# A change to a kernel

A Trainium2 kernel in raw Bass for eight cores. Each change is traced through the code before it is run; then its result is given, and at the end why.

## The inputs

From the reference program:

~~~python
kernel_name = 'mk_seq_postln_d1_jaxref_1024_c9778b'
def setup_inputs(seed: int = 0):
    np.random.seed(seed)
    _w = jnp.asarray
    def _L0_attn_setup():
        import jax, jax.numpy as jnp
        import numpy as np
        HEADS = 16
        DIM_HEAD = 64
        WINDOW = 128
        LOOK_BACKWARD = 1
        LOOK_FORWARD = 0
        THETA = 10000.0
        PAD_VALUE = -1
        def look_around(x, backward, forward, pad_value, axis):
            w = x.shape[axis]
            size = backward + forward + 1
            pads = [(0, 0)] * x.ndim
            pads[axis] = (backward, forward)
            p = jnp.pad(x, pads, constant_values=pad_value)
            segs = [jax.lax.slice_in_dim(p, s, s + w, axis=axis) for s in range(size)]
            return jnp.concatenate(segs, axis=axis + 1)
        def rotate_half(t):
            t1, t2 = jnp.split(t, 2, axis=-1)
            return jnp.concatenate([-t2, t1], axis=-1)
        key = jax.random.key(seed)
        k1, k2, k3 = jax.random.split(key, 3)
        dim = 1024
        x = jax.random.normal(k1, (4, 4096, dim), dtype=jnp.float32)
        W_qkv = jax.random.normal(k2, (dim, 3 * HEADS * DIM_HEAD), dtype=jnp.float32) * dim ** (-0.5)
        W_out = jax.random.normal(k3, (HEADS * DIM_HEAD, dim), dtype=jnp.float32) * (HEADS * DIM_HEAD) ** (-0.5)
        return {'x': x, 'W_qkv': W_qkv, 'W_out': W_out}
    _L0_attn_in = _L0_attn_setup()
    def _L0_ffn_setup():
        import jax, jax.numpy as jnp
        import numpy as np
        DIM = 1024
        HIDDEN = 3072
        SCALE = 1.0 / 127.0
        def _dequant(w_int, dtype):
            return w_int.astype(dtype) * jnp.asarray(SCALE, dtype)
        key = jax.random.key(seed)
        k_x, k_g, k_u, k_d = jax.random.split(key, 4)
        x = jax.random.normal(k_x, (4, 2048, DIM), dtype=jnp.float32)
        w_gate = jax.random.randint(k_g, (HIDDEN, DIM), -127, 128, dtype=jnp.int32)
        w_up = jax.random.randint(k_u, (HIDDEN, DIM), -127, 128, dtype=jnp.int32)
        w_down = jax.random.randint(k_d, (DIM, HIDDEN), -127, 128, dtype=jnp.int32)
        return {'x': x, 'w_gate': w_gate, 'w_up': w_up, 'w_down': w_down}
    _L0_ffn_in = _L0_ffn_setup()
    _d = {
        "L0_attn_x": _L0_attn_in["x"],
        "L0_attn_W_qkv": _L0_attn_in["W_qkv"],
        "L0_attn_W_out": _L0_attn_in["W_out"],
        "L0_ffn_w_gate": _L0_ffn_in["w_gate"],
        "L0_ffn_w_up": _L0_ffn_in["w_up"],
        "L0_ffn_w_down": _L0_ffn_in["w_down"],
    }
    _x0 = _d["L0_attn_x"]
    _d["L0_attn_x"] = jax.random.normal(jax.random.fold_in(jax.random.key(seed), 1), (16, 2048, 1024), dtype=_x0.dtype)
    del _x0
    return _d
~~~

## The kernel

This version passes the check below. Parts that the changes do not touch are left out, as marked.

~~~python
import numpy as np
import ml_dtypes
import concourse.bass as bass
import concourse.mybir as mybir
from concourse.bass_utils import run_bass_kernel_spmd
from contextlib import ExitStack
F32 = mybir.dt.float32
F16 = mybir.dt.float16
BF16 = mybir.dt.bfloat16
I32 = mybir.dt.int32
AF = mybir.ActivationFunctionType
ALU = mybir.AluOpType
NCORES = 8
B, S, D = 16, 2048, 1024
H, DH, WS = 16, 64, 128
HID = 3072
SEQ_PER_CORE = B // NCORES
TOK = SEQ_PER_CORE * S
TILE = 512
NT = TOK // TILE
TPS = NT // SEQ_PER_CORE
WPT = TILE // WS
DC = D // 128
HC = HID // 128
NPAIR = 8
NQKV = 24
LEAD = 7
ORDER = [0, 1, 2, 16, 17, 18, 19] + list(range(3, 16)) + [20, 21, 22, 23]
PLACE = {g: k for k, g in enumerate(ORDER)}
SLOT = {(22 * k) // 16: ORDER[LEAD + k] for k in range(NQKV - LEAD)}
SLOT_1 = {hc: 10 + hc for hc in range(6)}
SLOT_1.update({8 + 2 * k: 16 + k for k in range(8)})
AMONG_0 = {0: [(0, 10), (0, 11)], 1: [(0, 12)], 2: [(0, 13)], 3: [(0, 14), (0, 15)], 5: [(1, 0)], 6: [(1, 1)], 7: [(1, 2)]}
FREE_1 = [2, 2, 7, 8, 9, 10, 13, 14]
THETA = 10000.0
ESHIFT = 5.0
EPS = 1e-5
WD_AFTER = {hc: (2 * hc, 2 * hc + 2) for hc in range(12)}
QKV_BANK = [0, 1, 2, 3] + [(4, 6, 7, 5)[i % 4] for i in range(20)]
QKV_BANK_1 = [6, 7, 6, 0, 4, 0, 4, 0, 4] + [(6, 7, 5, 4)[i % 4] for i in range(15)]
QK_BANK_0 = [4, 5, 6, 7, 4, 5, 6, 7] + [6, 7] * 4
V_BANKS_0 = [4, 5, 6, 7, 0, 1, 2, 3]
D_BANK = [6, 7, 6, 7, 6, 7, 6, 7]
O_BANK = [[7, 6], [7, 6], [7, 6], [6, 7]]
def bank_of(t, i):
    if t == 0:
        return QK_BANK_0[i]
    return QKV_BANK_1[i] if t == 1 else QKV_BANK[PLACE[i]]
def gu_bank(t, hc):
    if t == NT - 1 and hc >= 2:
        return 6 if hc == 2 else 2 * ((hc - 1) % 2)
    return 2 * (hc % 2)
def slot_of(t):
    return SLOT if t else SLOT_1
def unit_of(t, u):
    if t == 0:
        return 2 * (u // 2 % 2) + u % 2, u // 4
    return u // 4, u % 4
# ... lines 59 to 82 left out
def build_core_program():
    nc = bass.Bass("TRN2", target_bir_lowering=False)
    x_fm = nc.dram_tensor("x_fm", [SEQ_PER_CORE, D, S], F32, kind="ExternalInput").ap()
    x_tm = nc.dram_tensor("x_tm", [SEQ_PER_CORE, S, D], F32, kind="ExternalInput").ap()
    wqk_d = nc.dram_tensor("wqk_d", [16, 128, 1024], F32, kind="ExternalInput").ap()
    wv_d = nc.dram_tensor("wv_d", [8, 128, 1024], F32, kind="ExternalInput").ap()
    wo_d = nc.dram_tensor("wo_d", [8, 128, 1024], F32, kind="ExternalInput").ap()
    wgu_d = nc.dram_tensor("wgu_d", [HC, 128, 2048], I32, kind="ExternalInput").ap()
    wd_d = nc.dram_tensor("wd_d", [HC, 128, 1024], I32, kind="ExternalInput").ap()
    out_tm = nc.dram_tensor("out_tm", [SEQ_PER_CORE, S, D], F32, kind="ExternalOutput").ap()
    cst = {k: nc.inline_tensor(v, "c_" + k).ap() for k, v in _host_tables().items()}
    with ExitStack() as top:
        sb = lambda name, shape, dt: top.enter_context(nc.sbuf_tensor(name, shape, dt))
# ... lines 96 to 101 left out
        wo = sb("wo", [128, 8 * 1024], F16)
        wd = sb("wd", [128, HC * 1024], BF16)
# ... lines 104 to 106 left out
        x16 = sb("x16", [128, DC * TILE], F16)
# ... lines 108 to 112 left out
        pt = [sb(f"pt{i}", [128, 1024], F16) for i in range(2)]
# ... lines 114 to 116 left out
        r1 = sb("r1", [128, 1024], F16)
# ... lines 118 to 127 left out
        ps = lambda name, shape: top.enter_context(nc.psum_tensor(name, shape, F32))
# ... lines 129 to 131 left out
        def bank(b):
            if b < 4:
                return sc[:, b * 512:(b + 1) * 512]
            if b < 6:
                return pvb[:, (b - 4) * 512:(b - 3) * 512]
            return dn[:, (b - 6) * 512:(b - 5) * 512]
        names = ["const", "tab", "ones", "x16a", "x16b", "wo", "wd", "xt0_ld2", "xt0_ld3",
                 "qk_mm", "v_mm", "s_mm", "pv_mm", "t_mm", "o_mm", "ty_mm", "g_mm", "u_mm", "d_mm",
                 "qk_ev", "v_ev", "exp", "t_ev", "ty_ev", "silu", "ln1", "rstd1", "ln2", "rstd2",
                 "rope_c", "rope_s", "rope", "mask", "rec", "nrm", "r1", "bn1", "ag1", "y", "h",
                 "r2", "bn2", "ag2", "fin", "carry"]
        names += [f"{n}{i}" for n in ("gu_ld", "qk_ld") for i in range(3)]
        names += [f"{n}{i}" for n in ("rot", "xt_ld", "out_st") for i in range(2)]
# ... lines 145 to 148 left out
        G = {n: top.enter_context(nc.semaphore("s_" + n)) for n in names}
        gu_ld = [G[f"gu_ld{i}"] for i in range(3)]
# ... lines 151 to 156 left out
        g0_ld = [G[f"g0_ld{i}"] for i in range(12)]
        wv_ld = [G[f"wv{i}"] for i in range(DC)]
        rot0 = [G[f"rot0_{i}"] for i in range(8)]
        h16 = h_sb.ap().bitcast(F16)
        q0_home = [h16[:, i * 1024:(i + 1) * 1024] for i in range(12)]
        q0_home += [gu[i // 2].ap().bitcast(F16)[:, (i % 2) * 1024:(i % 2 + 1) * 1024] for i in range(4)]
        g0_home = [wd[:, i * 2048:(i + 1) * 2048] for i in range(12)]
        spare = [y_tm.ap().bitcast(F16)[:, i * 1024:(i + 1) * 1024] for i in range(4)]
        spare += [y_fm.ap().bitcast(F16)[:, i * 1024:(i + 1) * 1024] for i in range(4)]
        spare += [r2[i // 2].ap().bitcast(F16)[:, (i % 2) * 1024:(i % 2 + 1) * 1024] for i in range(4)]
        def raw_of(t, j):
            if t == 0 and j >= 2:
                return spare[2 * j - 4]
            return spare[2 * j + 4] if t == 1 and j in (2, 3) else qraw[j % 2].ap()
        def rot_of(t, j):
            if t == 0 and j >= 2:
                return spare[2 * j - 3]
            return spare[2 * j + 5] if t == 1 and j in (2, 3) else rotb[j % 2].ap()
        def rot_done(t, j):
            if t == 0:
                return rot0[j], 64
            if t == 1:
                return (rot0[j], 128) if j in (2, 3) else (rot[j % 2], 64 * (1 if j < 2 else j // 2))
            return rot[j % 2], 64 * (3 + 4 * (t - 2) + j // 2 + 1)
        wd16 = wd.ap().bitcast(F16)
        attn0 = [wd16[:, (20 + i) * 1024:(21 + i) * 1024] for i in range(WPT)]
        pt_of = lambda t, u: wd16[:, (16 + u % 4) * 1024:(17 + u % 4) * 1024] if t == 0 and u % 4 >= 2 else pt[u % 2].ap()
        attn0_w = wd16[:, 20480:24576].rearrange("p (w c) -> p w c", w=WPT)
        gx_home = [x16.ap().bitcast(BF16)[:, i * 2048:(i + 1) * 2048] for i in range(2)]
        gx_home += [wv.ap().bitcast(BF16)[:, i * 2048:(i + 1) * 2048] for i in range(4)]
        xt0 = [gu[2].ap().bitcast(F16)[:, i * 1024:(i + 1) * 1024] for i in range(2)]
        k3 = k_sb.ap().rearrange("p (c n) -> p c n", c=DC)
        q3 = q_sb.ap().rearrange("p (c n) -> p c n", c=DC)
        y3 = y_fm.ap().rearrange("p (c n) -> p c n", c=DC)
# ... lines 191 to 197 left out
        def ty_bank(t, w):
            if t == NT - 1 and w == 2:
                return trbf_last
            return trbf[w] if t else trbf0[w]
# ... lines 202 to 204 left out
        def ring(n):
            return n if n < 24 * (NT - 1) + 9 else n - 6
        def rows_of(t, w):
            c0 = (t % TPS) * TILE + w * 128
            return t // TPS, c0, c0 + 128
        def on_tensor(e):
            def qkv(t, i):
                dst = bank(bank_of(t, i))
                if i == 0 and t:
                    e.wait_ge(G["x16a"], 16 * (t + 1))
                    e.wait_ge(G["x16b"], 16 * (t + 1))
                if t > 1 and PLACE[i] in (5, 6):
                    e.wait_ge(G["r1"], 8 * (t - 1) + PLACE[i] + 2)
                if t == 0:
                    if i < 4:
                        e.wait_ge(G["v_ev"], i + 1)
                    else:
                        e.wait_ge(G["qk_ev"], i - 3 if i < 8 else i - 1)
                elif t == 1 and i < 12:
                    if i in (3, 4):
                        e.wait_ge(G["exp"] if i == 3 else G["nrm"], 15 if i == 3 else 8)
                    elif i < 9:
                        e.wait_ge(G["qk_ev"], 15 + i if i < 3 else 16 + i - 1)
                    elif i < 11:
                        e.wait_ge(G["r1"], i - 2)
                    else:
                        e.wait_ge(G["ty_ev"], 4)
                elif t == 1 or PLACE[i] >= 8:
                    last = i - 4 if t == 1 else ORDER[PLACE[i] - 4]
                    if last < 16:
                        e.wait_ge(G["qk_ev"], 16 * t + last + 1)
                    else:
                        e.wait_ge(G["v_ev"], 8 * t + last - 15)
                if i < 16:
                    if t < 2:
                        wt = q0_home[i]
                        e.wait_ge(q0_ld[i], 16)
                    else:
                        n = 16 * (t - 2) + i
                        wt = qk[n % 3]
                        e.wait_ge(qk_ld[n % 3], 16 * (n // 3 + 1))
                    for dc in range(DC):
                        mm = e.matmul(out=dst, lhsT=wt[:, dc * 128:(dc + 1) * 128],
                                      rhs=x16[:, dc * TILE:(dc + 1) * TILE],
                                      start=(dc == 0), stop=(dc == DC - 1))
                    mm.then_inc(G["qk_mm"], 1)
                else:
                    w, half = (i - 16) // 2, i % 2
                    for dc in range(DC):
                        mm = e.matmul(out=dst, lhsT=x16[:, dc * TILE + w * 128:dc * TILE + (w + 1) * 128],
                                      rhs=wv[:, dc * 1024 + half * 512:dc * 1024 + (half + 1) * 512],
                                      start=(dc == 0), stop=(dc == DC - 1))
                    mm.then_inc(G["v_mm"], 1)
            def first_values():
                for dc in range(DC):
                    if dc == 0:
                        e.wait_ge(G["x16a"], 16)
                    elif dc == 4:
                        e.wait_ge(G["x16b"], 16)
                    e.wait_ge(wv_ld[dc], 16)
                    for b in V_BANKS_0:
# ... lines 266 to 269 left out
                        if dc == DC - 1:
                            mm.then_inc(G["v_mm"], 1)
            def scores(t, u):
                w, g = unit_of(t, u)
# ... lines 274 to 276 left out
                if t == 0 and u >= 2:
                    e.wait_ge(G["exp"], u - 1)
                if u < 2 and t:
                    e.wait_ge(G["h"], 24 * t - 1 + u)
                for pp in range(2):
                    c = 2 * g + pp
                    for blk in range(2):
                        if blk == 0 and w == 0 and t % TPS == 0:
                            continue
                        for sub in range(2):
# ... lines 287 to 289 left out
                            mm = e.matmul(out=sc[:, o0:o0 + 128],
                                          lhsT=k_sb[sub * 64:sub * 64 + 64, k0:k0 + 128],
                                          rhs=q_sb[sub * 64:sub * 64 + 64, q0:q0 + 128],
                                          start=True, stop=True)
                mm.then_inc(G["s_mm"], 1)
            def pv(t, p):
                e.wait_ge(G["mask"], 16 * t + 2 * p + 2)
                for u in (2 * p, 2 * p + 1):
                    w, g = unit_of(t, u)
                    for hh in range(4):
                        hd = 4 * g + hh
                        pc = (hh % 2) * 512 + (hh // 2) * 256
                        o0 = (u % 2) * 512 + hh * 128
                        for blk in range(2):
                            only = w == 0 and t % TPS == 0
                            if blk == 0 and only:
                                continue
                            mm = e.matmul(out=pvb[:, o0:o0 + 65],
                                          lhsT=pt_of(t, u)[:, pc + blk * 128:pc + (blk + 1) * 128],
                                          rhs=v4[:, w + blk, hd, :],
                                          start=(blk == 0 or only), stop=(blk == 1))
                mm.then_inc(G["pv_mm"], 1)
            def down(t, p, c0, c1):
                w, half = p // 2, p % 2
                if p == 0 and c0 == 0:
                    e.wait_ge(G["h"], 24 * (t + 1) - 4)
                    if t == 0:
                        e.wait_ge(G["wd"], 16 * HC)
                if p == 0 and c0 <= HC - 4 < c1:
                    late = True
# ... lines 320 to 328 left out
                if c1 == HC:
                    mm.then_inc(G["d_mm"], 1)
            def d_bank_free(t, p):
                if t == NT:
                    if p >= 2:
                        e.wait_ge(G["r2"], 8 * (t - 1) + p - 1)
                    return
                if p == 2:
                    e.wait_ge(G["r2"], 8 * (t - 1) + 1)
                elif p == 4 or p == 6:
                    e.wait_ge(G["ty_ev"], 4 * t + p // 2 - 1)
                elif p >= 3:
                    e.wait_ge(G["r1"], 8 * t + p - 2)
            def transp(t, w):
                e.wait_ge(G["nrm"], 8 * t + 2 * w + 2 if t else 7 + w // 2)
                src = attn_tm if t else attn0[w]
                dst = tr16_0[w % 2] if t == 0 else tr16
                if t == 0 and w == 0:
                    e.wait_ge(G["exp"], 15)
                for dc in range(DC):
                    mm = e.transpose(out=dst[:, dc * 128:(dc + 1) * 128],
                                     in_=src[:, dc * 128:(dc + 1) * 128], identity=id16[:])
                mm.then_inc(G["t_mm"], 1)
            def outp(t, w):
                e.wait_ge(G["t_ev"], 4 * t + w + 1)
                if t == 0 and w == 0:
                    e.wait_ge(G["wo"], 16 * 8)
                for half in range(2):
                    if t == 0:
                        if w == 0:
                            e.wait_ge(G["qk_ev"], 18 + half)
                        else:
                            e.wait_ge(G["r1"], 2 * w - 1 + half if w < 3 else 6 - half)
                    elif w == 3 and half == 0:
                        e.wait_ge(G["ty_ev"], 4 * t + (w if t < NT - 1 else 2))
                        if t == NT - 1:
                            e.wait_ge(G["r1"], 8 * t + 6)
                    elif t:
                        e.wait_ge(G["r2"], 8 * (t - 1) + (2 * w + 2 + half if w < 3 else 8))
                    for f in range(DC):
                        mm = e.matmul(out=bank(O_BANK[w][half]), lhsT=attn_fm[:, f * 128:(f + 1) * 128],
                                      rhs=wo[:, f * 1024 + half * 512:f * 1024 + (half + 1) * 512],
                                      start=(f == 0), stop=(f == DC - 1))
                    mm.then_inc(G["o_mm"], 1)
            def y_transp(t, w):
                e.wait_ge(G["y"], 4 * t + w + 1)
                if t == 0 and 0 < w < 3:
                    e.wait_ge(G["ty_ev"], w)
                dst = ty_bank(t, w)
                for dc in range(DC):
                    mm = e.transpose(out=dst[:, dc * 128:(dc + 1) * 128],
                                     in_=y_tm[:, w * 1024 + dc * 128:w * 1024 + (dc + 1) * 128],
                                     identity=idbf[:])
                mm.then_inc(G["ty_mm"], 1)
            def gate_up(t, hc, w0=0, w1=WPT):
                n = 24 * t + hc
                b0 = gu_bank(t, hc)
                if hc == 0 or w0:
                    e.wait_ge(G["ty_ev"], 4 * t + w1)
                elif hc >= 2:
                    if t == NT - 1 and hc == 2:
                        e.wait_ge(G["r1"], 8 * t + 8)
                    else:
                        e.wait_ge(G["h"], n - 2 if t == NT - 1 and hc < 5 else n - 1)
                if n < 12:
                    wt = g0_home[n]
                    e.wait_ge(g0_ld[n], 16)
                elif t == NT - 1 and 3 <= hc < 9:
                    wt = gx_home[hc - 3]
                    e.wait_ge(G[f"gx{hc - 3}"], 16)
                else:
                    r = ring(n)
                    wt = gu[r % 3]
                    e.wait_ge(gu_ld[r % 3], 16 * (r // 3 - 3))
                for part in range(2):
                    for dc in range(DC):
                        mm = e.matmul(out=bank(b0 + part)[:, w0 * 128:w1 * 128],
                                      lhsT=wt[:, part * 1024 + dc * 128:part * 1024 + (dc + 1) * 128],
                                      rhs=y_fm[:, dc * TILE + w0 * 128:dc * TILE + w1 * 128],
                                      start=(dc == 0), stop=(dc == DC - 1))
                    if w1 == WPT:
                        mm.then_inc(G["g_mm"] if part == 0 else G["u_mm"], 1)
            e.wait_ge(G["const"], 16 * 4)
            first_values()
            for i in range(10):
# ... lines 414 to 418 left out
                if p:
                    pv(0, p - 1)
                for t, i in AMONG_0.get(p, []):
                    qkv(t, i)
            transp(0, 0)
            pv(0, 7)
            qkv(1, 3)
            outp(0, 0)
            transp(0, 1)
            qkv(1, 4)
            outp(0, 1)
            transp(0, 2)
            y_transp(0, 0)
            qkv(1, 5)
            outp(0, 2)
            transp(0, 3)
            y_transp(0, 1)
            qkv(1, 6)
            outp(0, 3)
            y_transp(0, 2)
            qkv(1, 7)
            qkv(1, 8)
            y_transp(0, 3)
            qkv(1, 9)
            for hc in range(HC):
                gate_up(0, hc)
                if hc in slot_of(0):
                    qkv(1, slot_of(0)[hc])
            for t in range(1, NT + 1):
                prev = t - 1
# ... lines 449 to 511 left out
        def on_scalar(e):
            def qkv_out(t, i):
                src = bank(bank_of(t, i))
                if i < 16:
                    j = i // 2
                    e.wait_ge(G["qk_mm"], 16 * t + i + 1)
                    if i % 2 == 0 and t:
                        e.wait_ge(G["rope"], 8 * t + j - 1 if t > 1 else FREE_1[j])
                    e.copy(out=raw_of(t, j)[:, (i % 2) * 512:(i % 2 + 1) * 512], in_=src).then_inc(G["qk_ev"], 1)
                else:
                    w, half = (i - 16) // 2, i % 2
                    e.wait_ge(G["v_mm"], 8 * t + i - 15)
                    e.copy(out=v4[:, 1 + w, 8 * half:8 * half + 8, 0:64],
                           in_=src.rearrange("p (h c) -> p h c", h=8)).then_inc(G["v_ev"], 1)
            def exp(t, u):
                sb0 = (u % 2) * 1024
                e.wait_ge(G["s_mm"], 16 * t + u + 1)
                if unit_of(t, u)[0] == 0 and t % TPS == 0:
                    e.activation(out=pt_of(t, u).rearrange("p (x c) -> p x c", c=256)[:, :, 128:256],
                                 in_=sc[:, sb0:sb0 + 1024].rearrange("p (x c) -> p x c", c=256)[:, :, 128:256],
                                 func=AF.Exp, bias=consts[:, 0:1],
                                 scale=consts[:, 5:6]).then_inc(G["exp"], 1)
                else:
                    e.activation(out=pt_of(t, u), in_=sc[:, sb0:sb0 + 1024], func=AF.Exp,
                                 bias=consts[:, 0:1], scale=consts[:, 5:6]).then_inc(G["exp"], 1)
            def t_out(t, w):
                e.wait_ge(G["t_mm"], 4 * t + w + 1)
                e.copy(out=attn_fm[:], in_=tr16 if t else tr16_0[w % 2]).then_inc(G["t_ev"], 1)
            def ty_out(t, w):
                e.wait_ge(G["ty_mm"], 4 * t + w + 1)
                e.copy(out=y3[:, :, w * 128:(w + 1) * 128],
                       in_=ty_bank(t, w).rearrange("p (c n) -> p c n", c=DC)).then_inc(G["ty_ev"], 1)
            def rstd_1(t, w):
                n = 4 * t + w
                e.wait_ge(G["ag1"], n + 1)
                e.activation(out=rs1[:, 0:1], in_=ag1[:, 1:2], func=AF.Ln,
                             bias=consts[:, 3:4]).then_inc(G["ln1"], 1)
                e.wait_ge(G["ln1"], n + 1)
                e.activation(out=rs1[:, 1:2], in_=rs1[:, 0:1], func=AF.Exp,
                             scale=consts[:, 4:5]).then_inc(G["rstd1"], 1)
            def rstd_2(t, w):
                n = 4 * t + w
                e.wait_ge(G["ag2"], n + 1)
                e.activation(out=rs2[:, 0:1], in_=ag2[:, 1:2], func=AF.Ln,
                             bias=consts[:, 3:4]).then_inc(G["ln2"], 1)
                e.wait_ge(G["ln2"], n + 1)
                e.activation(out=rs2[:, 1:2], in_=rs2[:, 0:1], func=AF.Exp,
                             scale=consts[:, 4:5]).then_inc(G["rstd2"], 1)
            def silu(t, hc):
                n = 24 * t + hc
                e.wait_ge(G["g_mm"], n + 1)
                if n >= 2:
                    e.wait_ge(G["h"], n - 1)
                e.activation(out=a_sb[hc % 2], in_=bank(gu_bank(t, hc)), func=AF.Silu,
                             scale=consts[:, 1:2]).then_inc(G["silu"], 1)
            e.wait_ge(G["const"], 16 * 4)
            e.wait_ge(G["ones"], 1)
            for n, b in enumerate(V_BANKS_0):
                e.wait_ge(G["v_mm"], n + 1)
                e.copy(out=v4[:, 1 + b // 2, 8 * (b % 2):8 * (b % 2) + 8, 0:64],
                       in_=bank(b).rearrange("p (h c) -> p h c", h=8)).then_inc(G["v_ev"], 1)
            for i in range(10):
                qkv_out(0, i)
            for p in range(NPAIR):
                exp(0, 2 * p)
                exp(0, 2 * p + 1)
                for t, i in AMONG_0.get(p, []):
                    qkv_out(t, i)
            t_out(0, 0)
            qkv_out(1, 3)
            t_out(0, 1)
            qkv_out(1, 4)
            rstd_1(0, 0)
            t_out(0, 2)
            ty_out(0, 0)
            qkv_out(1, 5)
            rstd_1(0, 1)
            t_out(0, 3)
            ty_out(0, 1)
            qkv_out(1, 6)
            rstd_1(0, 2)
            ty_out(0, 2)
            qkv_out(1, 7)
            qkv_out(1, 8)
            rstd_1(0, 3)
            ty_out(0, 3)
            qkv_out(1, 9)
            for hc in range(HC):
                silu(0, hc)
                if hc in slot_of(0):
                    qkv_out(1, slot_of(0)[hc])
            for t in range(1, NT):
                nxt = t + 1 < NT
# ... lines 605 to 639 left out
        def on_vector(e):
            def rope_dst(j):
                g = j // 2
                if j % 2 == 0:
                    return k3[:, 2 * g:2 * g + 2, 128:640]
                return q3[:, 2 * g:2 * g + 2, :]
            def rope_cos(t, j):
                if j == 0:
                    e.wait_ge(G["tab"], 16 * (t + 1))
                e.wait_ge(G["qk_ev"], 16 * t + 2 * j + 2)
                e.tensor_tensor(out=rope_dst(j), in0=raw_of(t, j).rearrange("p (c n) -> p c n", c=2),
                                in1=cosb, op=ALU.mult).then_inc(G["rope_c"], 1)
            def rope_sin(t, j):
                n = 8 * t + j
                rb = rot_of(t, j).rearrange("p (c n) -> p c n", c=2)
                e.wait_ge(*rot_done(t, j))
                e.tensor_tensor(out=rb, in0=rb, in1=sinb, op=ALU.mult).then_inc(G["rope_s"], 1)
                e.wait_ge(G["rope_s"], n + 1)
                e.tensor_tensor(out=rope_dst(j), in0=rope_dst(j), in1=rb, op=ALU.add).then_inc(G["rope"], 1)
            def mask_p(t, u):
                e.wait_ge(G["exp"], 16 * t + u + 1)
                p3 = pt_of(t, u).rearrange("p (x c) -> p x c", c=256)
                if unit_of(t, u)[0] == 0 and t % TPS == 0:
                    e.tensor_tensor(out=p3[:, :, 128:256], in0=p3[:, :, 128:256], in1=maskb[:, :, 128:256],
                                    op=ALU.min).then_inc(G["mask"], 1)
                else:
                    e.tensor_tensor(out=p3, in0=p3, in1=maskb, op=ALU.min).then_inc(G["mask"], 1)
            def norm_p(t, p):
# ... lines 668 to 672 left out
                if t == 0:
                    g = p // 2
                    e.tensor_tensor(out=attn0_w[:, 2 * half:2 * half + 2, 256 * g:256 * g + 256].rearrange(
                                        "p w (h c) -> p w h c", h=4),
                                    in0=pv3[:, :, 0:64].rearrange("p (w h) c -> p w h c", w=2),
                                    in1=recb.ap().rearrange("p (w h) -> p w h", w=2).unsqueeze(3).broadcast_to(
                                        [128, 2, 4, 64]),
                                    op=ALU.mult).then_inc(G["nrm"], 1)
                    return
                e.tensor_tensor(out=attn_tm[:, half * 512:(half + 1) * 512].rearrange("p (h c) -> p h c", h=8),
                                in0=pv3[:, :, 0:64], in1=recb.ap().unsqueeze(2).broadcast_to([128, 8, 64]),
                                op=ALU.mult).then_inc(G["nrm"], 1)
            def res_1(t, w, half):
                n = 4 * t + w
                if n in (2, 3):
                    e.wait_ge(G["xt0_ld2"] if n == 2 else G["xt0_ld3"], 16)
                elif half == 0:
                    e.wait_ge(xt_ld[n % 2], 16 * max(1, n // 2))
                xw = xt0[n - 2] if n in (2, 3) else xt[n % 2]
                hs = slice(half * 512, (half + 1) * 512)
                if t == 0 and w and half == 0:
                    e.wait_ge(G["y"], n)
                e.wait_ge(G["o_mm"], 2 * n + half + 1)
                e.tensor_tensor(out=r1[:, hs], in0=bank(O_BANK[w][half]), in1=xw[:, hs],
                                op=ALU.add).then_inc(G["r1"], 1)
                e.wait_ge(G["r1"], 2 * n + half + 1)
                e.bn_stats(out=st1[:, 6 * half:6 * half + 6], in_=r1[:, hs]).then_inc(G["bn1"], 1)
                if half == 1:
                    e.wait_ge(G["bn1"], 2 * n + 2)
                    e.bn_aggr(out=ag1[:], in_=st1[:]).then_inc(G["ag1"], 1)
            def y_norm(t, w):
                n = 4 * t + w
                e.wait_ge(G["rstd1"], n + 1)
                e.tensor_scalar(out=y_tm[:, w * 1024:(w + 1) * 1024], in0=r1[:], scalar1=ag1[:, 0:1],
                                scalar2=rs1[:, 1:2], op0=ALU.subtract, op1=ALU.mult).then_inc(G["y"], 1)
# ... lines 708 to 722 left out
            def final(t, w):
                n = 4 * t + w
                e.wait_ge(G["rstd2"], n + 1)
                e.tensor_scalar(out=r2[n % 2][:], in0=r2[n % 2][:], scalar1=ag2[:, 0:1],
                                scalar2=rs2[:, 1:2], op0=ALU.subtract, op1=ALU.mult).then_inc(G["fin"], 1)
            def h_mul(t, hc):
                n = 24 * t + hc
                e.wait_ge(G["silu"], n + 1)
                e.wait_ge(G["u_mm"], n + 1)
                e.tensor_tensor(out=h_sb[:, hc * TILE:(hc + 1) * TILE], in0=a_sb[hc % 2],
                                in1=bank(gu_bank(t, hc) + 1), op=ALU.mult).then_inc(G["h"], 1)
            def carry():
                e.tensor_copy(out=k3[:, :, 0:128], in_=k3[:, :, 512:640]).then_inc(G["carry"], 1)
                e.tensor_copy(out=vhat[:, 0:1040], in_=vhat[:, 4160:5200]).then_inc(G["carry"], 1)
            def rope_among(t, hc):
                if t == 1 and hc == 1:
                    rope_sin(1, 3)
                    rope_cos(1, 4)
                if t == 1 and hc == 2:
                    rope_sin(1, 4)
                one, two = slot_of(t - 1).get(hc - 1, 0), slot_of(t - 1).get(hc - 2, 0)
                if one % 2 == 1 and one < 16:
                    rope_cos(t, one // 2)
                if two % 2 == 1 and two < 16:
                    rope_sin(t, two // 2)
            e.memset(vhat.ap().rearrange("p (x c) -> p x c", c=65)[:, :, 64:65], 1.0).then_inc(G["ones"], 1)
            for j in range(2):
                rope_cos(0, j)
# ... lines 751 to 776 left out
            norm_p(0, 7)
            for w in range(WPT):
                res_1(0, w, 0)
                res_1(0, w, 1)
                y_norm(0, w)
                rope_cos(1, w)
                if w < 3:
                    rope_sin(1, w)
            for hc in range(HC):
                h_mul(0, hc)
                rope_among(1, hc)
            for t in range(1, NT):
                nxt = t + 1 < NT
                for p in range(NPAIR):
# ... lines 791 to 824 left out
                res_2(NT - 1, p)
                if p % 2 == 1:
                    final(NT - 1, p // 2)
        def on_gpsimd(e):
            def x16_load(t, k):
                s, c0 = t // TPS, (t % TPS) * TILE
                e.dma_start(out=x16.ap().rearrange("p (c n) -> p c n", c=DC)[:, 4 * k:4 * k + 4, :],
                            in_=x_fm[s, 512 * k:512 * (k + 1), c0:c0 + TILE].rearrange(
                                "(c p) n -> p c n", p=128)).then_inc(G["x16b"] if k else G["x16a"], 16)
            def xt_load(n):
                s, a, b = rows_of(n // 4, n % 4)
                if n == 2:
                    e.dma_start(out=xt0[0], in_=x_tm[s, a:b, :]).then_inc(G["xt0_ld2"], 16)
                    return
                if n == 3:
                    e.dma_start(out=xt0[1], in_=x_tm[s, a:b, :]).then_inc(G["xt0_ld3"], 16)
                    return
                if n >= 2:
                    e.wait_ge(G["r1"], 2 * (n - 1))
                e.dma_start(out=xt[n % 2][:], in_=x_tm[s, a:b, :]).then_inc(xt_ld[n % 2], 16)
            def qk_load(t, i):
                n = 16 * (t - 2) + i
                if n >= 3:
                    e.wait_ge(G["qk_mm"], 32 + n - 2)
                e.dma_start(out=qk[n % 3][:], in_=wqk_d[i]).then_inc(qk_ld[n % 3], 16)
            def gu_load(n):
                r = ring(n)
                if n >= 15:
                    e.wait_ge(G["u_mm"], n - 8 if n > r and r < 24 * (NT - 1) + 6 else n - 2)
                elif n == 14:
                    e.wait_ge(G["r1"], 8)
                e.dma_start(out=gu[r % 3][:], in_=wgu_d[n % HC]).then_inc(gu_ld[r % 3], 16)
            def gx_load(i):
                e.dma_start(out=gx_home[i], in_=wgu_d[3 + i]).then_inc(G[f"gx{i}"], 16)
            def wd_load(i):
                e.wait_ge(G["u_mm"], i // 2 + 1)
                e.dma_start(out=wd[:, i * 1024:(i + 1) * 1024], in_=wd_d[i]).then_inc(G["wd"], 16)
            def wv_load(dc):
                e.dma_start(out=wv[:, dc * 1024:(dc + 1) * 1024], in_=wv_d[dc]).then_inc(wv_ld[dc], 16)
            def g0_loads(a, b):
                for hc in range(a, b):
                    e.dma_start(out=g0_home[hc], in_=wgu_d[hc]).then_inc(g0_ld[hc], 16)
            for k in range(2):
                x16_load(0, k)
                for dc in range(4 * k, 4 * k + 4):
                    wv_load(dc)
            for i in range(16):
                e.dma_start(out=q0_home[i], in_=wqk_d[i]).then_inc(q0_ld[i], 16)
            for w in range(WPT):
                xt_load(w)
            e.wait_ge(G["qk_mm"], 16)
            x16_load(1, 0)
            x16_load(1, 1)
            for dc in range(DC):
                e.dma_start(out=wo[:, dc * 1024:(dc + 1) * 1024], in_=wo_d[dc]).then_inc(G["wo"], 16)
            g0_loads(0, 9)
            e.wait_ge(G["pv_mm"], 8)
            g0_loads(9, 10)
            e.wait_ge(G["t_mm"], 4)
            g0_loads(10, 12)
            for hc in range(HC):
                for i in range(*WD_AFTER.get(hc, (0, 0))):
                    wd_load(i)
                if hc in (4, 5):
                    e.wait_ge(G["qk_mm"], 30 if hc == 4 else 32)
                    gu_load(8 + hc)
                elif hc == 6:
                    gu_load(14)
                elif hc >= 12 and hc + 3 < HC:
                    gu_load(hc + 3)
            for t in range(1, NT):
                nxt = t + 1 < NT
                xt_load(4 * t)
                for i in range(3):
                    gu_load(24 * t + i)
                e.wait_ge(G["s_mm"], 16 * t + 1)
                xt_load(4 * t + 1)
# ... lines 902 to 911 left out
                else:
                    e.wait_ge(G["qk_mm"], 16 * NT)
                    e.wait_ge(G["v_mm"], 8 * NT)
                    for i in range(6):
                        gx_load(i)
# ... lines 917 to 920 left out
        def on_sync(e):
            def rotate(t, j):
                e.wait_ge(G["qk_ev"], 16 * t + 2 * j + 2)
                raw, turned = raw_of(t, j), rot_of(t, j)
                done = rot_done(t, j)[0]
                for r0 in (0, 64):
                    e.dma_start(out=turned[r0:r0 + 32, :], in_=raw[r0 + 32:r0 + 64, :]).then_inc(done, 16)
                    e.dma_start(out=turned[r0 + 32:r0 + 64, :], in_=raw[r0:r0 + 32, :]).then_inc(done, 16)
            def tab_load(t):
                if t:
                    e.wait_ge(G["rope"], 8 * t)
                e.dma_start(out=cs[:], in_=cst["cs"][t % TPS]).then_inc(G["tab"], 16)
            def store(t, w):
                n = 4 * t + w
                s, a, b = rows_of(t, w)
                e.wait_ge(G["fin"], n + 1)
                e.dma_start(out=out_tm[s, a:b, :], in_=r2[n % 2][:]).then_inc(out_st[n % 2], 16)
            e.dma_start(out=consts[:], in_=cst["consts"]).then_inc(G["const"], 16)
            e.dma_start(out=mask[:], in_=cst["mask"]).then_inc(G["const"], 16)
            e.dma_start(out=id16[:], in_=cst["id16"]).then_inc(G["const"], 16)
            e.dma_start(out=idbf[:], in_=cst["idbf"]).then_inc(G["const"], 16)
            tab_load(0)
            for j in range(8):
# ... lines 944 to 966 left out
_NC_CACHE = {}
def _get_program():
    if "nc" not in _NC_CACHE:
        _NC_CACHE["nc"] = build_core_program()
    return _NC_CACHE["nc"]
# ... lines 972 to 977 left out
    wd = np.asarray(L0_ffn_w_down, dtype=np.int32)
# ... lines 979 to 1008 left out
~~~

## The check

Each version is built for the chip and then run in the instruction-level simulator with its race detector on. The run must end, and the outputs must be finite and agree with the reference within bounds. A version can fail by a data race, a semaphore race, a deadlock, NaN or inf, wrong values, a read of memory that it has not written, or a refusal by the build. The simulator fills memory that was never written with NaN and refuses most reads of bytes that still belong to an earlier tile.

## Change 1, to the kernel above

~~~diff
--- before.py
+++ after.py
@@ -28,16 +28,17 @@
 ORDER = [0, 1, 2, 16, 17, 18, 19] + list(range(3, 16)) + [20, 21, 22, 23]
 PLACE = {g: k for k, g in enumerate(ORDER)}
 SLOT = {(22 * k) // 16: ORDER[LEAD + k] for k in range(NQKV - LEAD)}
-SLOT_1 = {hc: 10 + hc for hc in range(6)}
-SLOT_1.update({8 + 2 * k: 16 + k for k in range(8)})
-AMONG_0 = {0: [(0, 10), (0, 11)], 1: [(0, 12)], 2: [(0, 13)], 3: [(0, 14), (0, 15)], 5: [(1, 0)], 6: [(1, 1)], 7: [(1, 2)]}
+ORDER_1 = list(range(12)) + [16, 17, 12, 13, 14, 15] + list(range(18, 24))
+PLACE_1 = {g: k for k, g in enumerate(ORDER_1)}
+SLOT_1 = {hc: ORDER_1[12 + hc] for hc in range(12)}
+AMONG_0 = {0: [(0, 10), (0, 11)], 1: [(0, 12)], 2: [(0, 13)], 3: [(0, 14), (0, 15)],
+           4: [(1, 0)], 5: [(1, 1)], 6: [(1, 2)], 7: [(1, 3)]}
 FREE_1 = [2, 2, 7, 8, 9, 10, 13, 14]
 THETA = 10000.0
 ESHIFT = 5.0
 EPS = 1e-5
-WD_AFTER = {hc: (2 * hc, 2 * hc + 2) for hc in range(12)}
 QKV_BANK = [0, 1, 2, 3] + [(4, 6, 7, 5)[i % 4] for i in range(20)]
-QKV_BANK_1 = [6, 7, 6, 0, 4, 0, 4, 0, 4] + [(6, 7, 5, 4)[i % 4] for i in range(15)]
+QKV_BANK_1 = [6, 7, 6, 7, 0, 4, 0, 4, 0, 4, 6, 7, 5, 4] + [(6, 7, 5, 4)[i % 4] for i in range(10)]
 QK_BANK_0 = [4, 5, 6, 7, 4, 5, 6, 7] + [6, 7] * 4
 V_BANKS_0 = [4, 5, 6, 7, 0, 1, 2, 3]
 D_BANK = [6, 7, 6, 7, 6, 7, 6, 7]
@@ -45,7 +46,7 @@
 def bank_of(t, i):
     if t == 0:
         return QK_BANK_0[i]
-    return QKV_BANK_1[i] if t == 1 else QKV_BANK[PLACE[i]]
+    return QKV_BANK_1[PLACE_1[i]] if t == 1 else QKV_BANK[PLACE[i]]
 def gu_bank(t, hc):
     if t == NT - 1 and hc >= 2:
         return 6 if hc == 2 else 2 * ((hc - 1) % 2)
@@ -135,7 +136,7 @@
             if b < 6:
                 return pvb[:, (b - 4) * 512:(b - 3) * 512]
             return dn[:, (b - 6) * 512:(b - 5) * 512]
-        names = ["const", "tab", "ones", "x16a", "x16b", "wo", "wd", "xt0_ld2", "xt0_ld3",
+        names = ["const", "tab", "ones", "x16a", "x16b", "x16a_1", "x16b_1", "wo", "wd", "xt0_ld2", "xt0_ld3",
                  "qk_mm", "v_mm", "s_mm", "pv_mm", "t_mm", "o_mm", "ty_mm", "g_mm", "u_mm", "d_mm",
                  "qk_ev", "v_ev", "exp", "t_ev", "ty_ev", "silu", "ln1", "rstd1", "ln2", "rstd2",
                  "rope_c", "rope_s", "rope", "mask", "rec", "nrm", "r1", "bn1", "ag1", "y", "h",
@@ -160,7 +161,7 @@
         h16 = h_sb.ap().bitcast(F16)
         q0_home = [h16[:, i * 1024:(i + 1) * 1024] for i in range(12)]
         q0_home += [gu[i // 2].ap().bitcast(F16)[:, (i % 2) * 1024:(i % 2 + 1) * 1024] for i in range(4)]
-        g0_home = [wd[:, i * 2048:(i + 1) * 2048] for i in range(12)]
+        g0_home = [wd[:, i * 2048:(i + 1) * 2048] for i in range(10)]
         spare = [y_tm.ap().bitcast(F16)[:, i * 1024:(i + 1) * 1024] for i in range(4)]
         spare += [y_fm.ap().bitcast(F16)[:, i * 1024:(i + 1) * 1024] for i in range(4)]
         spare += [r2[i // 2].ap().bitcast(F16)[:, (i % 2) * 1024:(i % 2 + 1) * 1024] for i in range(4)]
@@ -179,9 +180,12 @@
                 return (rot0[j], 128) if j in (2, 3) else (rot[j % 2], 64 * (1 if j < 2 else j // 2))
             return rot[j % 2], 64 * (3 + 4 * (t - 2) + j // 2 + 1)
         wd16 = wd.ap().bitcast(F16)
-        attn0 = [wd16[:, (20 + i) * 1024:(21 + i) * 1024] for i in range(WPT)]
-        pt_of = lambda t, u: wd16[:, (16 + u % 4) * 1024:(17 + u % 4) * 1024] if t == 0 and u % 4 >= 2 else pt[u % 2].ap()
-        attn0_w = wd16[:, 20480:24576].rearrange("p (w c) -> p w c", w=WPT)
+        attn0 = [wd16[:, (16 + i) * 1024:(17 + i) * 1024] for i in range(WPT)]
+        pt_of = lambda t, u: wd16[:, (12 + u % 4) * 1024:(13 + u % 4) * 1024] if t == 0 and u % 4 >= 2 else pt[u % 2].ap()
+        attn0_w = wd16[:, 16384:20480].rearrange("p (w c) -> p w c", w=WPT)
+        x1_16 = wd16[:, 20480:24576]
+        x16_ld = lambda t, k: G[("x16b" if k else "x16a") + ("_1" if t == 1 else "")]
+        x_of = lambda t: x1_16 if t == 1 else x16.ap()
         gx_home = [x16.ap().bitcast(BF16)[:, i * 2048:(i + 1) * 2048] for i in range(2)]
         gx_home += [wv.ap().bitcast(BF16)[:, i * 2048:(i + 1) * 2048] for i in range(4)]
         xt0 = [gu[2].ap().bitcast(F16)[:, i * 1024:(i + 1) * 1024] for i in range(2)]
@@ -211,8 +215,8 @@
             def qkv(t, i):
                 dst = bank(bank_of(t, i))
                 if i == 0 and t:
-                    e.wait_ge(G["x16a"], 16 * (t + 1))
-                    e.wait_ge(G["x16b"], 16 * (t + 1))
+                    e.wait_ge(x16_ld(t, 0), 16 * max(1, t))
+                    e.wait_ge(x16_ld(t, 1), 16 * max(1, t))
                 if t > 1 and PLACE[i] in (5, 6):
                     e.wait_ge(G["r1"], 8 * (t - 1) + PLACE[i] + 2)
                 if t == 0:
@@ -220,21 +224,25 @@
                         e.wait_ge(G["v_ev"], i + 1)
                     else:
                         e.wait_ge(G["qk_ev"], i - 3 if i < 8 else i - 1)
-                elif t == 1 and i < 12:
-                    if i in (3, 4):
-                        e.wait_ge(G["exp"] if i == 3 else G["nrm"], 15 if i == 3 else 8)
-                    elif i < 9:
-                        e.wait_ge(G["qk_ev"], 15 + i if i < 3 else 16 + i - 1)
-                    elif i < 11:
-                        e.wait_ge(G["r1"], i - 2)
+                elif t == 1 and PLACE_1[i] < 14:
+                    k = PLACE_1[i]
+                    if k in (4, 5):
+                        e.wait_ge(G["exp"] if k == 4 else G["nrm"], 15 if k == 4 else 8)
+                    elif k < 10:
+                        e.wait_ge(G["qk_ev"], 15 + k)
+                    elif k < 12:
+                        e.wait_ge(G["r1"], k - 3)
+                    elif k == 12:
+                        e.wait_ge(G["ty_ev"], 4)
                     else:
-                        e.wait_ge(G["ty_ev"], 4)
+                        e.wait_ge(G["qk_ev"], 26)
                 elif t == 1 or PLACE[i] >= 8:
-                    last = i - 4 if t == 1 else ORDER[PLACE[i] - 4]
+                    last = ORDER_1[PLACE_1[i] - 4] if t == 1 else ORDER[PLACE[i] - 4]
                     if last < 16:
                         e.wait_ge(G["qk_ev"], 16 * t + last + 1)
                     else:
                         e.wait_ge(G["v_ev"], 8 * t + last - 15)
+                xs = x_of(t)
                 if i < 16:
                     if t < 2:
                         wt = q0_home[i]
@@ -245,13 +253,13 @@
                         e.wait_ge(qk_ld[n % 3], 16 * (n // 3 + 1))
                     for dc in range(DC):
                         mm = e.matmul(out=dst, lhsT=wt[:, dc * 128:(dc + 1) * 128],
-                                      rhs=x16[:, dc * TILE:(dc + 1) * TILE],
+                                      rhs=xs[:, dc * TILE:(dc + 1) * TILE],
                                       start=(dc == 0), stop=(dc == DC - 1))
                     mm.then_inc(G["qk_mm"], 1)
                 else:
                     w, half = (i - 16) // 2, i % 2
                     for dc in range(DC):
-                        mm = e.matmul(out=dst, lhsT=x16[:, dc * TILE + w * 128:dc * TILE + (w + 1) * 128],
+                        mm = e.matmul(out=dst, lhsT=xs[:, dc * TILE + w * 128:dc * TILE + (w + 1) * 128],
                                       rhs=wv[:, dc * 1024 + half * 512:dc * 1024 + (half + 1) * 512],
                                       start=(dc == 0), stop=(dc == DC - 1))
                     mm.then_inc(G["v_mm"], 1)
@@ -356,7 +364,7 @@
                 for half in range(2):
                     if t == 0:
                         if w == 0:
-                            e.wait_ge(G["qk_ev"], 18 + half)
+                            e.wait_ge(G["qk_ev"], 20 - half)
                         else:
                             e.wait_ge(G["r1"], 2 * w - 1 + half if w < 3 else 6 - half)
                     elif w == 3 and half == 0:
@@ -390,7 +398,7 @@
                         e.wait_ge(G["r1"], 8 * t + 8)
                     else:
                         e.wait_ge(G["h"], n - 2 if t == NT - 1 and hc < 5 else n - 1)
-                if n < 12:
+                if n < 10:
                     wt = g0_home[n]
                     e.wait_ge(g0_ld[n], 16)
                 elif t == NT - 1 and 3 <= hc < 9:
@@ -399,7 +407,7 @@
                 else:
                     r = ring(n)
                     wt = gu[r % 3]
-                    e.wait_ge(gu_ld[r % 3], 16 * (r // 3 - 3))
+                    e.wait_ge(gu_ld[r % 3], 16 * ((r - 10) // 3 + 1))
                 for part in range(2):
                     for dc in range(DC):
                         mm = e.matmul(out=bank(b0 + part)[:, w0 * 128:w1 * 128],
@@ -422,24 +430,25 @@
                     qkv(t, i)
             transp(0, 0)
             pv(0, 7)
-            qkv(1, 3)
+            qkv(1, 4)
             outp(0, 0)
             transp(0, 1)
-            qkv(1, 4)
+            qkv(1, 5)
             outp(0, 1)
             transp(0, 2)
             y_transp(0, 0)
-            qkv(1, 5)
+            qkv(1, 6)
             outp(0, 2)
             transp(0, 3)
             y_transp(0, 1)
-            qkv(1, 6)
+            qkv(1, 7)
             outp(0, 3)
             y_transp(0, 2)
-            qkv(1, 7)
             qkv(1, 8)
+            qkv(1, 9)
+            qkv(1, 10)
             y_transp(0, 3)
-            qkv(1, 9)
+            qkv(1, 11)
             for hc in range(HC):
                 gate_up(0, hc)
                 if hc in slot_of(0):
@@ -578,24 +587,25 @@
                 for t, i in AMONG_0.get(p, []):
                     qkv_out(t, i)
             t_out(0, 0)
-            qkv_out(1, 3)
+            qkv_out(1, 4)
             t_out(0, 1)
-            qkv_out(1, 4)
+            qkv_out(1, 5)
             rstd_1(0, 0)
             t_out(0, 2)
             ty_out(0, 0)
-            qkv_out(1, 5)
+            qkv_out(1, 6)
             rstd_1(0, 1)
             t_out(0, 3)
             ty_out(0, 1)
-            qkv_out(1, 6)
+            qkv_out(1, 7)
             rstd_1(0, 2)
             ty_out(0, 2)
-            qkv_out(1, 7)
             qkv_out(1, 8)
+            qkv_out(1, 9)
             rstd_1(0, 3)
+            qkv_out(1, 10)
             ty_out(0, 3)
-            qkv_out(1, 9)
+            qkv_out(1, 11)
             for hc in range(HC):
                 silu(0, hc)
                 if hc in slot_of(0):
@@ -735,11 +745,11 @@
                 e.tensor_copy(out=k3[:, :, 0:128], in_=k3[:, :, 512:640]).then_inc(G["carry"], 1)
                 e.tensor_copy(out=vhat[:, 0:1040], in_=vhat[:, 4160:5200]).then_inc(G["carry"], 1)
             def rope_among(t, hc):
+                if t == 1 and hc == 0:
+                    rope_sin(1, 4)
+                    rope_cos(1, 5)
                 if t == 1 and hc == 1:
-                    rope_sin(1, 3)
-                    rope_cos(1, 4)
-                if t == 1 and hc == 2:
-                    rope_sin(1, 4)
+                    rope_sin(1, 5)
                 one, two = slot_of(t - 1).get(hc - 1, 0), slot_of(t - 1).get(hc - 2, 0)
                 if one % 2 == 1 and one < 16:
                     rope_cos(t, one // 2)
@@ -780,8 +790,8 @@
                 res_1(0, w, 1)
                 y_norm(0, w)
                 rope_cos(1, w)
-                if w < 3:
-                    rope_sin(1, w)
+                rope_sin(1, w)
+            rope_cos(1, 4)
             for hc in range(HC):
                 h_mul(0, hc)
                 rope_among(1, hc)
@@ -828,9 +838,9 @@
         def on_gpsimd(e):
             def x16_load(t, k):
                 s, c0 = t // TPS, (t % TPS) * TILE
-                e.dma_start(out=x16.ap().rearrange("p (c n) -> p c n", c=DC)[:, 4 * k:4 * k + 4, :],
+                e.dma_start(out=x_of(t).rearrange("p (c n) -> p c n", c=DC)[:, 4 * k:4 * k + 4, :],
                             in_=x_fm[s, 512 * k:512 * (k + 1), c0:c0 + TILE].rearrange(
-                                "(c p) n -> p c n", p=128)).then_inc(G["x16b"] if k else G["x16a"], 16)
+                                "(c p) n -> p c n", p=128)).then_inc(x16_ld(t, k), 16)
             def xt_load(n):
                 s, a, b = rows_of(n // 4, n % 4)
                 if n == 2:
@@ -849,10 +859,12 @@
                 e.dma_start(out=qk[n % 3][:], in_=wqk_d[i]).then_inc(qk_ld[n % 3], 16)
             def gu_load(n):
                 r = ring(n)
-                if n >= 15:
+                if n >= 13:
                     e.wait_ge(G["u_mm"], n - 8 if n > r and r < 24 * (NT - 1) + 6 else n - 2)
-                elif n == 14:
+                elif n == 11:
                     e.wait_ge(G["r1"], 8)
+                else:
+                    e.wait_ge(G["qk_mm"], 32)
                 e.dma_start(out=gu[r % 3][:], in_=wgu_d[n % HC]).then_inc(gu_ld[r % 3], 16)
             def gx_load(i):
                 e.dma_start(out=gx_home[i], in_=wgu_d[3 + i]).then_inc(G[f"gx{i}"], 16)
@@ -870,28 +882,30 @@
                     wv_load(dc)
             for i in range(16):
                 e.dma_start(out=q0_home[i], in_=wqk_d[i]).then_inc(q0_ld[i], 16)
+            x16_load(1, 0)
+            x16_load(1, 1)
             for w in range(WPT):
                 xt_load(w)
-            e.wait_ge(G["qk_mm"], 16)
-            x16_load(1, 0)
-            x16_load(1, 1)
             for dc in range(DC):
                 e.dma_start(out=wo[:, dc * 1024:(dc + 1) * 1024], in_=wo_d[dc]).then_inc(G["wo"], 16)
-            g0_loads(0, 9)
+            g0_loads(0, 7)
             e.wait_ge(G["pv_mm"], 8)
-            g0_loads(9, 10)
+            g0_loads(7, 8)
             e.wait_ge(G["t_mm"], 4)
-            g0_loads(10, 12)
+            g0_loads(8, 10)
             for hc in range(HC):
-                for i in range(*WD_AFTER.get(hc, (0, 0))):
-                    wd_load(i)
-                if hc in (4, 5):
-                    e.wait_ge(G["qk_mm"], 30 if hc == 4 else 32)
-                    gu_load(8 + hc)
-                elif hc == 6:
-                    gu_load(14)
-                elif hc >= 12 and hc + 3 < HC:
+                if hc < 10:
+                    wd_load(2 * hc)
+                    wd_load(2 * hc + 1)
+                if hc == 5:
+                    for n in range(10, 13):
+                        gu_load(n)
+                elif 10 <= hc < HC - 3:
                     gu_load(hc + 3)
+                if hc == 12:
+                    e.wait_ge(G["v_mm"], 16)
+                    for i in range(20, HC):
+                        e.dma_start(out=wd[:, i * 1024:(i + 1) * 1024], in_=wd_d[i]).then_inc(G["wd"], 16)
             for t in range(1, NT):
                 nxt = t + 1 < NT
                 xt_load(4 * t)
~~~

### Trace

1. Hunks in order.
- Tables: `ORDER_1`, `PLACE_1`, `SLOT_1` (hc 0..11), and `AMONG_0` with (1,0)..(1,3) at p = 4..7. `WD_AFTER` is removed and `QKV_BANK_1` is indexed by place.
- Semaphores `x16a_1` and `x16b_1`.
- `g0_home` shrinks to 10. `attn0` moves to wd16 16384:20480, the spare `pt` to 14336:16384, and `x1_16` takes 20480:24576.
- Tensor queue: x waits, bank waits, `outp` wait 20 - half, gu threshold, items shifted by one.
- Scalar queue: the same shift. Vector queue: `rope_sin(1,3)` and `rope_cos(1,4)` move earlier.
- GpSimd queue: x16(1) loads are early and unguarded, the `qk_mm` 16 wait is gone, g0 splits at 7/8/10, gu loads start at 10, wd 20..23 come last.

2. Table lengths. `ORDER_1` has 12 + 6 + 6 = 24 entries and `QKV_BANK_1` has 14 + 10 = 24. Places 0..3 are in `AMONG_0`, 4..11 are issued one by one, and 12..23 sit in slots hc 0..11. Every item occurs once on both the tensor and scalar queues, in the same order.

3. Does the new `x1_16` collide inside `wd`? It needs 8 × 512 = 4096 fp16, and 20480:24576 is 4096. g0 homes end at 20480, attn0 at 20480 and pt at 16384, so no printed user touches those bytes before the load. The later writer is wd 20..23, issued after `e.wait_ge(G["v_mm"], 16)`. Tile 0 gives 8 and tile 1 gives 8, the last being place 23, `qkv(1,23)`. By the Trainium skill's TensorE page, matmuls complete in program order, so every read of `x1_16` is finished.

4. The other `wd` tenants. `g0_loads(0,7)` fills 0:14336, free from the start. Home 7 is 14336:16384, exactly the spare pt (u % 4 = 2, 3), guarded by `pv_mm` 8, the last pair. Homes 8 and 9 are attn0, guarded by `t_mm` 4. `wd_load(i)` for i = 0..19 covers half of home i//2 and waits `u_mm` i//2 + 1. Total wd loads are 20 + 4 = 24, which meets `16 * HC`. The dropped `qk_mm` 16 wait also stood before the wo loads, but no printed line aliases `wo`.

5. x semaphores. `x16_load(1, k)` signals the `_1` pair and tile 1 waits 16 there. Then x16a gets tiles 0, 2, ..., 7: tile 2 waits 32 with two loads, tile 7 waits 112 with seven. Later `x16_load` calls are in omitted lines, but the count goes through `x16_ld`.

6. PSUM for early tile 1 items. Place 0 (bank 6) waits `qk_ev` 15, which is (0,14). Place 1 (bank 7) waits 16; place 2 waits 17, (1,0); place 3 waits 18, (1,1). `outp(0,0)` half 0 in bank 7 waits 20, (1,3), and half 1 in bank 6 waits 19, (1,2). Place 4 in bank 0 waits `exp` 15, the last even score; place 5 in bank 4 waits `nrm` 8. Places 6..9 wait 21..24, meaning items 4..7, the previous owners of banks 0, 4, 0, 4. Places 10 and 11 wait r1 7 and 8: `outp(0,3)` used 6 then 7.

7. Slot items. Place 12 (item 16, bank 5) waits `ty_ev` 4. Place 13 (item 17, bank 4) waits `qk_ev` 26, which is item 9. Place 14 (item 12, bank 6) waits 27, item 10; 15 waits 28, item 11. Place 16 (bank 5) waits `v_ev` 9, item 16; 17 waits 10. Places 18..21 wait `qk_ev` 29..32; 22 and 23 wait `v_ev` 11 and 12. All match the owner of the bank.

8. Could `qkv(1,11)` in bank 7, now straight after `y_transp(0,3)` and before `gate_up(0,0)`'s `ty_ev` 4 wait, write over an unread y transpose? The definition of `trbf0` is left out. The printed waits put `ty_ev` 4 on the first user of bank 5 and only r1 on banks 6 and 7, so nothing printed places it in bank 7. This stays a residual doubt.

9. Raw buffers and ropes. Item 4 goes to spare[8] (tile 0's j = 6 raw) and waits rope 7; item 6 waits 8. Item 8 waits rope 9, given by `rope_sin(1,0)` at w = 0. Item 10 waits 10, given at w = 1, and the vector queue reaches both without needing those items. Item 12 at hc 2 waits 13, from `rope_sin(1,4)` after `h_mul(0,0)`; item 14 at hc 4 waits 14, from hc 1. In `rope_among`, slot 3 holds 13, giving cos 6 at hc 4 and sin 6 at hc 5; slot 5 holds 15, giving cos 7 at hc 6 and sin 7 at hc 7. Items 17..23 are refused by `< 16`. Each j occurs once, in order.

10. A cycle around w = 3? Tensor `qkv(1,10)` waits r1 7; the vector gives it after `y_norm(0,2)`, needing `rstd_1(0,2)`, placed on scalar after item 7. `y_norm(0,3)` needs `rstd_1(0,3)`, after item 9 and before item 10. Then `rope_cos(1,3)` needs 24 and `rope_cos(1,4)` needs 26, both evicted by then. `rope_sin(1,3)` needs rotate(1,3), itself waiting 24; the sync order is omitted but unchanged. No cycle.

11. The gu ring. Load 10 goes to gu[1] (q0 homes 14, 15) and 12 to gu[0] (12, 13), both after `qk_mm` 32, which item 15 reaches at hc 5. Load 11 goes to gu[2] over xt0 after r1 8. Load 13 waits `u_mm` 11, which frees 10. Thresholds: r = 10, 11, 12 give 16, r = 13 gives 32, matching the counts. gpsimd at hc 5 needs `u_mm` 6, r1 8 and item 15, all ahead of `gate_up(0,10)`. Load 15 is issued before the `v_mm` 16 wait, so that wait blocks nothing the tensor queue needs by hc 11. q0 homes 0..11 lie under h; all their readers now precede `gate_up(0,0)`.

12. Tile 1's values now land in `vhat` from hc 0. `v_mm` 9 follows `pv(0,7)` on the tensor queue, and `ty_ev` 4 follows `y_norm(0,3)`. The call of `carry` is omitted; it must precede `rope_cos(1,0)`, which overwrites k3 512:640, so it also precedes these writes. Banks 6 and 7 for `down(0, ...)` are safe: `h` 20 implies `silu(0,19)`, after the last `qkv_out` at hc 11.

13. Weighing: the riskiest new access is the tile 1 x in `wd` 20480:24576, closed by the `v_mm` 16 wait ahead of the wd 20..23 loads. The only open point is the unseen `trbf0` bank against bank 7. No fault is found in printed lines, so a pass is forecast.

Verdict before the run: it passes the check (chance of passing: 85 in 100).

### Result

The version passed the check. It also gave the right result on a Trainium2 chip.

## Why change 1 passed

A near version failed with a semaphore race:

~~~text
SemaphoreRace: Pool (I-14306) increments semaphore 103:s_x16a from 16 to 32 and is not ordered after PE (I-46)'s wait for it >= 16, which can be met by Pool (I-14280) (incremented it to 16) and also by this update: on hardware the wait may pass after either.
~~~

From that version to this one:

~~~diff
--- before.py
+++ after.py
@@ -137,5 +137,5 @@
                 return pvb[:, (b - 4) * 512:(b - 3) * 512]
             return dn[:, (b - 6) * 512:(b - 5) * 512]
-        names = ["const", "tab", "ones", "x16a", "x16b", "wo", "wd", "xt0_ld2", "xt0_ld3",
+        names = ["const", "tab", "ones", "x16a", "x16b", "x16a_1", "x16b_1", "wo", "wd", "xt0_ld2", "xt0_ld3",
                  "qk_mm", "v_mm", "s_mm", "pv_mm", "t_mm", "o_mm", "ty_mm", "g_mm", "u_mm", "d_mm",
                  "qk_ev", "v_ev", "exp", "t_ev", "ty_ev", "silu", "ln1", "rstd1", "ln2", "rstd2",
@@ -185,4 +185,5 @@
         attn0_w = wd16[:, 16384:20480].rearrange("p (w c) -> p w c", w=WPT)
         x1_16 = wd16[:, 20480:24576]
+        x16_ld = lambda t, k: G[("x16b" if k else "x16a") + ("_1" if t == 1 else "")]
         x_of = lambda t: x1_16 if t == 1 else x16.ap()
         gx_home = [x16.ap().bitcast(BF16)[:, i * 2048:(i + 1) * 2048] for i in range(2)]
@@ -215,6 +216,6 @@
                 dst = bank(bank_of(t, i))
                 if i == 0 and t:
-                    e.wait_ge(G["x16a"], 16 * (t + 1))
-                    e.wait_ge(G["x16b"], 16 * (t + 1))
+                    e.wait_ge(x16_ld(t, 0), 16 * max(1, t))
+                    e.wait_ge(x16_ld(t, 1), 16 * max(1, t))
                 if t > 1 and PLACE[i] in (5, 6):
                     e.wait_ge(G["r1"], 8 * (t - 1) + PLACE[i] + 2)
@@ -840,5 +841,5 @@
                 e.dma_start(out=x_of(t).rearrange("p (c n) -> p c n", c=DC)[:, 4 * k:4 * k + 4, :],
                             in_=x_fm[s, 512 * k:512 * (k + 1), c0:c0 + TILE].rearrange(
-                                "(c p) n -> p c n", p=128)).then_inc(G["x16b"] if k else G["x16a"], 16)
+                                "(c p) n -> p c n", p=128)).then_inc(x16_ld(t, k), 16)
             def xt_load(n):
                 s, a, b = rows_of(n // 4, n % 4)
~~~

The easiest place to break is the tile 1 input load. The change issues `x16_load(1, 0)` and `x16_load(1, 1)` with no wait before them: `e.wait_ge(G["qk_mm"], 16)` is gone, and the load goes to `x1_16` inside `wd`.

The destination bytes are safe. `x1_16` is wd16 20480:24576, above the g0 homes and attn0, which both end at 20480. The next writer, wd 20..23, follows `e.wait_ge(G["v_mm"], 16)`, the last tile 1 value product.

The counter was the other risk. In the near version both tiles' loads increment `x16a`. The message says PE waits for it at 16, that the first Pool increment can meet this, and that the second one, 16 to 32, is not ordered after that wait. The rule comes from the message: a wait must not be meetable by a later increment that is ordered neither after the wait nor after the increments that the wait counted. The Trainium skill's DMA page gives the hardware ground: each participating engine posts its own +1, so two DMAs in flight on one semaphore can fill a count between them.

Here `x16_ld` sends tile 1 to `x16a_1` and `x16b_1`. `first_values` waits 16 on `x16a` and `x16b`, which only tile 0 has raised by then. Tile 1 waits `16 * max(1, t)` = 16 on its own pair; tile 2 waits 32 after two loads, tiles 0 and 2.

The trace in hindsight. The forecast was right. Step 5 recounted the split pair correctly (16 for tile 1, 32 for tile 2, 112 for tile 7), but only as thresholds. It never asked whether the unguarded second load could meet the tile 0 wait, which is the danger the near run shows; steps 3 and 13 put the main risk in the bytes of `x1_16`.

Step 10, "Then `rope_cos(1,3)` needs 24 and `rope_cos(1,4)` needs 26", is the right count.

Step 11, "all their readers now precede `gate_up(0,0)`", holds: places 0 to 11 are issued first.

Step 8's doubt about `trbf0` and bank 7 rested on a left-out line; the passing run shows no such conflict in the simulator. Steps 5, 10 and 12 leaned in part on omitted loads, sync order and `carry`.

To carry over. When a wait that separated two loads on one semaphore is removed, and the earlier load's wait does not take the total of both, check that the later load's increment is still ordered after the earlier load's wait or after the earlier load's increment, or that it now counts on its own semaphore.
